# A change to a kernel

A Trainium2 kernel in raw Bass. Each change is traced through the code before it is run; then its result is given, and at the end why.

## The inputs

From the reference program:

~~~python
kernel_name = 'mk_flamingo_gated_d4_seqx_r8_f17b95'
~~~

The reference program's inputs, by name, type and shape:

~~~text
x: float32 [16, 64, 128]
ctx_1024: float32 [16, 64, 128]
mask_BxS_ff1: float32 [16, 64]
mask_BxS2_ik0: int32 [16, 64]
g_xattn: float32 [4]
g_ffn: float32 [4]
L0_ffn_gate_w: float32 [8, 128]
L0_ffn_gate_b: float32 [8]
L0_ffn_w1: float32 [8, 128, 512]
L0_ffn_b1: float32 [8, 512]
L0_ffn_w2: float32 [8, 512, 128]
L0_ffn_b2: float32 [8, 128]
L1_xattn_wq: float32 [128, 128]
L1_xattn_bq: float32 [128]
L1_xattn_wk: float32 [128, 128]
L1_xattn_bk: float32 [128]
L1_xattn_wv: float32 [128, 128]
L1_xattn_bv: float32 [128]
L1_xattn_wo: float32 [128, 128]
L1_xattn_bo: float32 [128]
L1_ffn_Wg: float32 [8, 128]
L1_ffn_W1: float32 [8, 352, 128]
L1_ffn_W2: float32 [8, 128, 352]
L1_ffn_W3: float32 [8, 352, 128]
L2_xattn_Ws: float32 [128, 128]
L2_xattn_W: float32 [128, 128]
L2_xattn_w: float32 [128, 1]
L2_xattn_b: float32 [1, 128]
L2_xattn_Wcw: float32 [1, 128]
L2_xattn_bcw: float32 [1]
L2_xattn_Wcb: float32 [1, 128]
L2_xattn_bcb: float32 [1]
L2_ffn_Wg: float32 [16, 128]
L2_ffn_W1: float32 [16, 128, 128]
L2_ffn_b1: float32 [16, 128]
L2_ffn_W2: float32 [16, 128, 128]
L2_ffn_b2: float32 [16, 128]
L2_ffn_W3: float32 [16, 128, 128]
L2_ffn_b3: float32 [16, 128]
L3_xattn_W_q: float32 [128, 128]
L3_xattn_W_k: float32 [128, 128]
L3_xattn_W_v: float32 [128, 128]
L3_xattn_W_o: float32 [128, 128]
L3_ffn_shared_up: float32 [1, 128, 512]
L3_ffn_shared_down: float32 [1, 512, 128]
L3_ffn_routed_up: float32 [8, 128, 512]
L3_ffn_routed_down: float32 [8, 512, 128]
L3_ffn_router_w: float32 [128, 8]
~~~

## The kernel

This version passes the check below. Parts that the changes do not touch are left out, as marked.

~~~python
import itertools
from contextlib import ExitStack
import numpy as np
import concourse.bass as bass
from concourse import mybir
F32 = mybir.dt.float32
F32R = mybir.dt.float32r
BF16 = mybir.dt.bfloat16
I32 = mybir.dt.int32
ACT = mybir.ActivationFunctionType
ALU = mybir.AluOpType
AX = mybir.AxisListType.X
P = 128
B, S = 16, 64
T = B * S
TILES = T // P
HALF = T // 2
HT = TILES // 2
HEADS, HD = 16, 8
# ... lines 20 to 24 left out
    def __init__(self, layer, experts, hidden, gated, slots, topk, ahead, orders, routed=None):
        self.layer, self.experts, self.gated, self.slots, self.topk, self.ahead = layer, experts, gated, slots, topk, ahead
# ... lines 27 to 50 left out
        at = self.end[self.done(e, t) - 1] + quarters
# ... lines 52 to 58 left out
    def who(self, step, quarters, t=None):
# ... lines 60 to 72 left out
def bcast(ap, dim, count):
    shape = list(ap.shape)
    return ap.unsqueeze(dim).broadcast_to(shape[:dim] + [count] + shape[dim:])
def flamingo(nc, a, out):
    ctx = ExitStack()
    with ctx:
# ... lines 79 to 118 left out
        rope, hmask, rmask, perm = packed["rope"], packed["hmask"], packed["rmask"], packed["perm"]
# ... lines 120 to 134 left out
        gT = sb("gT", [16, T])
# ... lines 136 to 140 left out
        ps = ctx.enter_context(nc.psum_tensor("ps", [P, 8, 512], F32))
        kexp = work[:, 0:4 * T].rearrange("p (b h k) -> p b h k", b=B, h=4)
        q_rows = work[:, 4 * T:6 * T].rearrange("p (r t) -> p r t", r=2)
        s_sub = work[:, 8 * T:10 * T].rearrange("p (r c) -> p r c", r=2)
        p_exp, p_tr = y_g, g_sb
        k_raw = g_sb
        qT, aoT = xc, sq
        SCB = (2, 0)
        DOTS = (6, 5)
# ... lines 150 to 159 stand in the diff
        pairs = work[:, 0:12 * T].rearrange("p (r c) -> p r c", r=6)
        g_all = work[:, 4 * T:12 * T].rearrange("p (e t) -> p e t", e=8)
        g_half = work[:, 4 * T:12 * T].rearrange("p (e t) -> p e t", e=16)
        table = sb("table", [P, 1])
        h_part = [h_act[:, i // 2, (i % 2) * HALF:(i % 2 + 1) * HALF] for i in range(4)]
        h_part += [y_g[:, i // 2, (i % 2) * HALF:(i % 2 + 1) * HALF] for i in range(4)]
        values1 = vblk[0][:].rearrange("p b h c -> p (b h c)")
        h_part += [tile[:, i * HALF:(i + 1) * HALF] for tile, count in ((txt, 2), (kT[0], 2), (values1, 4)) for i in range(count)]
# ... lines 168 to 186 left out
        ln = {k: sem(f"ln_{k}") for k in ("mean", "xc", "sq", "var", "eps", "rstd", "bc", "n", "hi", "lo")}
        pre = {k: sem(f"pre_{k}") for k in ("kv", "scan", "proj", "k", "v", "vcp", "kcp", "txt", "txtcp", "uv", "uvcp", "uv_dram", "uv_in", "wo")}
        at = {k: sem(f"at_{k}") for k in ("q", "qT", "q_rows_lo", "q_rows_hi", "kexp", "sc", "max", "sub", "exp", "tr", "trcp", "pv", "ao", "aot", "aocp", "proj")}
        x2 = {k: sem(f"x2_{k}") for k in ("feat", "fb", "sumA", "sumB", "tanh", "dot", "soft", "exp", "wb", "tw", "d", "bc")}
        once = {k: sem(f"rt_{k}") for k in ("logit", "cur", "e", "w", "gtr", "gT", "rows")}
# ... lines 192 to 199 left out
        def linker(eng, s):
            count = [0]
            def link(ins):
                count[0] += 1
                ins.then_inc(s, 1)
                eng.wait_ge(s, count[0])
            return link
        def half(t):
            return slice(t * HALF, (t + 1) * HALF)
# ... lines 209 to 211 left out
        def nth(m, t=0):
            return m.layer + 1 + (t if m.layer == 2 else m.layer == 3)
# ... lines 214 to 224 left out
        def gates_through(m, e, t):
            return 2 * e + t + 1 if m.gated else e + 1
        def quarter(m, step):
            return m.begin[step] % 4
# ... lines 229 to 234 stand in the diff
        def sum_of(g, features, part=slice(0, 32)):
            b, f = g // 2, (g // 2) % (B // 2) * S + 32 * (g % 2)
            count = part.stop - part.start
            return (pairs[:, g % 6].rearrange("p (f s) -> p f s", s=S)[:, part], bcast(features[:, f + part.start:f + part.stop], 2, S),
                    bcast(txt[:, b * S:(b + 1) * S], 1, count))
# ... lines 240 to 243 left out
        def _(sp):
# ... lines 245 to 248 left out
            def load(m, e):
# ... lines 250 to 253 left out
                dst = w_f32[:, u * m.width:(u + 1) * m.width]
                src = a[f"w{m.layer}"][bass.ds(e, 1)].rearrange("e p w -> (e p) w")
                sp.dma_start(dst, src).then_inc(w_in[m.layer][u], 16)
            def load_up2(g):
                dst = (w_f32 if g < 2 else work)[:, (g % 2) * 8 * P:(g % 2 + 1) * 8 * P].rearrange("p (e w) -> p e w", e=4)
                sp.dma_start(dst, a["w2"][4 * g:4 * g + 4, :, 0:2 * P].rearrange("e p w -> p e w")).then_inc(w2_up_in[g], 16)
            def load_down2(g):
                dst = (w_f32[:, 8 * P:16 * P] if g == 0 else diag[:, :]).rearrange("p (e w) -> p e w", e=8)
                sp.dma_start(dst, a["w2"][8 * g:8 * g + 8, :, 2 * P:3 * P].rearrange("e p w -> p e w")).then_inc(w2_down_in[g], 16)
# ... lines 263 to 271 left out
            for m in MOES:
# ... lines 273 to 310 left out
                sp.wait_ge(once["gT"], nth(m))
                sp.dma_start(g_rows[m.layer], gT[0:m.routed, :]).then_inc(once["rows"], 16)
                sp.wait_ge(once["rows"], 16 * nth(m))
# ... lines 314 to 322 left out
        def _(pe):
            def keep_busy(count, bank):
                for _ in range(count):
                    pe.matmul(ps[:, bank], warm[:, 0:P], warm[:, :], start=True, stop=True)
            def norm_mean(j, t):
                if j:
                    pe.wait_ge(x_done[t], j)
                pe.matmul(ps[:, LNBANK[j, t][0]], cen_w, x[:, half(t)], start=True, stop=True).then_inc(ln["mean"], 1)
            def norm_var(j, t):
                pe.wait_ge(ln["sq"], 2 * j + t + 1)
                for i in range(HT):
                    c = t * HT + i
                    mm = pe.matmul(ps[:, LNBANK[j, t][1], i:i + 1], sq[:, c * P:(c + 1) * P], var_w[:, :], start=True, stop=True)
                mm.then_inc(ln["var"], 1)
            def norm_spread(j, t):
                pe.wait_ge(ln["rstd"], 2 * j + t + 1)
                if LNBANK[j, t][2] == LNBANK[j, t][0]:
                    pe.wait_ge(ln["xc"], 2 * j + t + 1)
                for i in range(HT):
                    c = t * HT + i
                    mm = pe.matmul(ps[:, LNBANK[j, t][2], i * P:(i + 1) * P], rstd[:, c:c + 1].broadcast_to([P, P]), ident, start=True, stop=True)
                mm.then_inc(ln["bc"], 1)
            def logits(m, t):
                E, bank = m.routed, 6 + (t if m.layer == 2 else 0)
                pe.wait_ge(ln["n"], 2 * (2 * m.layer + 1) + t + 1)
                for c in range(t * HT, (t + 1) * HT):
                    mm = pe.matmul(ps[:, bank, c * E:(c + 1) * E], n[:, c * P:(c + 1) * P], wg[m.layer], start=True, stop=True)
                mm.then_inc(once["logit"], 1)
            def norm_rest(j):
# ... lines 352 to 355 left out
                else:
                    keep_busy(2, 7)
                logits(MOES[j // 2], 0)
                norm_var(j, 1)
                pe.wait_ge(ln["xc"], 2 * j + 2)
            def prepare_keys(i, t, r):
                if i == 0 and t == 0:
                    pe.wait_ge(pre["vcp"], r + 1)
                if t == 1 and i == 0:
                    pe.wait_ge(pre["kcp"], r + 1)
                if i == 1:
# ... lines 367 to 373 stand in the diff
                if i == 0 and q >= 2:
                    pe.wait_ge(pre["kcp"], 4)
                    pe.wait_ge(pre["vcp"], q)
# ... lines 377 to 381 left out
                for b in range(4 * q, 4 * q + 4):
                    for h2 in range(2):
                        mm = pe.matmul(ps[h2 * S:(h2 + 1) * S, VBANK[i][q], (b % 4) * P:(b % 4 + 1) * P],
                                       ctxT[:, b * S:(b + 1) * S], w[:, 4], start=True, stop=True)
                mm.then_inc(pre["v"], 1)
# ... lines 387 to 390 left out
            def prepare_weighted():
                pe.wait_ge(x2["fb"], 1)
                for t in range(2):
                    mm = pe.matmul(ps[0:2, t], l2uvpad, ctxT[:, half(t)], start=True, stop=True)
                mm.then_inc(pre["uv"], 1)
            def queries(i, t):
# ... lines 397 to 409 stand in the diff
                for low in range(2):
                    cols = slice(256 * low, 256 * low + 256)
                    for top in range(2):
                        rows = slice(64 * top, 64 * top + 64)
                        for b in range(2):
                            c = p * P + b * S
                            mm = pe.matmul(ps[b * S:(b + 1) * S, SCB[p % 2] + top, cols], q_rows[rows, low, c:c + S],
                                           kexp[rows, 2 * p + b], start=True, stop=True)
                mm.then_inc(at["sc"], 1)
            def attention(i):
                w = (wqk1, wqk3)[i]
                base = PAIRS * i
                def turn(p):
                    g = base + p
                    pe.wait_ge(at["exp"], g + 1)
                    for hp in range(8):
                        if hp % 4 == 0 and g:
                            pe.wait_ge(at["trcp"], 2 * g - 1 + hp // 4)
                        mm = pe.transpose(ps[:, 4 + hp // 4, (hp % 4) * P:(hp % 4 + 1) * P],
                                          p_exp[:, p % 2, hp * P:(hp + 1) * P], ident)
                        if hp % 4 == 3:
                            mm.then_inc(at["tr"], 1)
                def values(p):
# ... lines 433 to 440 stand in the diff
                        for b in range(2):
                            mm = pe.matmul(ps[b * S:(b + 1) * S, 6, hp * 18:(hp + 1) * 18],
                                           p_tr[:, p % 2, hp * P + b * S:hp * P + (b + 1) * S],
                                           vblk[i][:, 2 * p + b, hp], start=True, stop=True)
                    mm.then_inc(at["pv"], 1)
                def turn_out(p):
                    g = base + p
# ... lines 448 to 453 stand in the diff
                    pe.wait_ge(pre["wo"], i + 1)
                    pe.matmul(ps[:, OBANK[t]], w[:, 5], aoT[:, half(t)], start=True, stop=True).then_inc(at["proj"], 1)
                if i == 0:
                    keep_busy(4, 4)
# ... lines 458 to 461 left out
                    keep_busy(2, 4)
                    norm_spread(2, 1)
                else:
                    scores(1, 0)
                    norm_mean(6, 1)
                    scores(1, 1)
                    norm_var(6, 1)
                    keep_busy(2, 4)
# ... lines 470 to 477 stand in the diff
                        project(0)
# ... lines 479 to 485 stand in the diff
                turn_out(PAIRS - 1)
                keep_busy(2, 1)
                project(1)
                keep_busy(2, 1)
# ... lines 490 to 494 left out
            def features(t):
                pe.wait_ge(ln["n"], 2 * 4 + t + 1)
                for bank in sorted({FEAT[t], FEAT_COPY[t]}, reverse=True):
                    pe.matmul(ps[:, bank], l2w[:, 1], n[:, half(t)], start=True, stop=True).then_inc(x2["feat"], 1)
            def mask_dots(t):
                pe.wait_ge(in_pack["mask"], 16)
                pe.wait_ge(consts, 2)
                dots = ps[:, DOTS[t]].rearrange("p (f s) -> p f s", s=S)
                pe.matmul(dots, ident, bcast(mbias[:, 1], 1, 8), start=True, stop=False)
            def pair_sums():
                for g in range(2 * B):
# ... lines 506 to 540 left out
                    for q in range(4):
                        mm = pe.matmul(ps[32 * q:32 * q + 32, DOTS[g // B]], l2pad[:, 31 - g:63 - g],
                                       pairs[:, g % 6, q * 512:(q + 1) * 512], start=False, stop=(g % B == B - 1))
                    mm.then_inc(x2["dot"], 1)
            def moe(m, after={}):
                s, L = mo[m.layer], m.layer
                E = m.routed
# ... lines 548 to 550 left out
                def products(dst, e, lo, size, rows, hi, low, first=True, last=True):
                    passes = [(w_hi, hi), (w_hi, low), (w_lo, hi)]
                    for c, (wt, mv) in enumerate(passes):
                        for i in range(len(dst)):
                            mm = pe.matmul(dst[i], wap(wt, e, lo, size, rows), mv[i],
                                           start=(first and c == 0), stop=(last and c == 2))
                    return mm
                def up(step):
# ... lines 559 to 563 left out
                    if not m.gated:
# ... lines 565 to 568 left out
                        mm = products([ps[0:size, q + i] for i in range(len(halves_of(t)))], e, f, size, P,
# ... lines 570 to 575 left out
                    if L == 2:
                        for i in range(2):
                            hi, lo = (w[:, i * P:(i + 1) * P] for w in (up2_hi(e), up2_lo(e)))
                            dst = ps[:, 2 * sl + i]
                            pe.matmul(dst, hi, n_hi[:, half(t)], start=True, stop=False)
                            pe.matmul(dst, hi, n_lo[:, half(t)], start=False, stop=False)
                            mm = pe.matmul(dst, lo, n_hi[:, half(t)], start=False, stop=True)
                        mm.then_inc(s["hid"], 1)
                        return
                    f, size = m.chunks[k]
                    for i in range(2):
                        mm = products([ps[0:size, 2 * sl + i]], e, i * m.hidden + f, size, P, [n_hi[:, half(t)]], [n_lo[:, half(t)]])
                    mm.then_inc(s["hid"], 1)
                def down(step):
# ... lines 590 to 600 left out
                    if step == m.index(e, t)[0]:
                        if e == 1:
                            pe.wait_ge(once["gT"], nth(m))
# ... lines 604 to 613 left out
                def turn_gates(ts=(0, 1)):
                    pe.wait_ge(once["w"], nth(m, ts[0]))
                    w = route_view("w", E)
                    for t in ts:
                        for c in range(HT):
                            mm = pe.transpose(ps[0:E, 6 + t, c * P:(c + 1) * P], w[:, t * HT + c], ident)
                    mm.then_inc(once["gtr"], 1)
                def out_bias(t):
                    pe.wait_ge(once["gT"], nth(m, t))
                    pe.matmul(ps[:, 4 + t], packed["mb2out"][0:E, :], gT[0:E, half(t)], start=True, stop=False)
                def spread_gate(step):
                    e, _, t = m.steps[step]
                    if step == 1:
                        pe.wait_ge(once["e"], nth(m, 1))
                    if step >= 2:
                        pe.wait_ge(s["scaled"], step - 1)
                    pe.matmul(ps[:, 6 + step % 2], ident[0:E, e:e + 1].broadcast_to([E, P]), gT[0:E, half(t)], start=True, stop=True).then_inc(s["sel"], 1)
                if L == 2:
                    for g in pair_sums():
                        if g == 29:
                            pe.wait_ge(ln["lo"], 2 * L + 1)
                            up(0)
                        if g == 30:
# ... lines 637 to 644 stand in the diff
                    weights_out(1, 1)
                    up(4)
                    norm_mean(5, 1)
                    up(5)
                    norm_var(5, 1)
                    up(6)
                    up(7)
                    norm_spread(5, 1)
                    up(8)
# ... lines 654 to 659 stand in the diff
                    for step in range(12, m.ahead):
                        up(step)
                elif L == 1:
                    pe.wait_ge(ln["lo"], 2 * L + 1)
# ... lines 664 to 668 left out
                    pe.wait_ge(ln["lo"], 2 * L + 2)
                else:
                    pe.wait_ge(ln["lo"], 2 * L + 1)
# ... lines 672 to 680 left out
                    pe.wait_ge(ln["lo"], 2 * L + 2)
                for step in range(m.total):
                    for later in range(m.ahead_of(step - 1), m.ahead_of(step)):
                        up(later)
                    down(step)
                    if L == 2 and step + 2 < SPREAD_BY_PE:
# ... lines 687 to 694 stand in the diff
                        prepare_values(0, 3)
                    if L != 2 and step == 5:
                        if L == 0:
                            pe.wait_ge(pre["vcp"], 4)
# ... lines 699 to 702 left out
            keep_busy(8, 7)
# ... lines 704 to 715 left out
            pe.wait_ge(ln["xc"], 2)
# ... lines 717 to 726 left out
            pe.wait_ge(pre["kcp"], 3)
            logits(MOES[0], 0)
            pe.wait_ge(ln["xc"], 4)
# ... lines 730 to 741 left out
        def _(act):
            def norm_square(j, t):
                act.wait_ge(ln["mean"], 2 * j + t + 1)
                act.activation(sq[:, half(t)], ps[:, LNBANK[j, t][0]], ACT.Square).then_inc(ln["sq"], 1)
            def norm_copy(j, t):
                act.copy(xc[:, half(t)], ps[:, LNBANK[j, t][0]]).then_inc(ln["xc"], 1)
            def norm_high(j, t):
                act.wait_ge(ln["n"], 2 * j + t + 1)
                act.copy(n_hi[:, half(t)], n[:, half(t)]).then_inc(ln["hi"], 1)
# ... lines 751 to 759 left out
            def copy_values(i, q):
# ... lines 761 to 763 left out
                for h2 in range(2):
                    rows = slice(64 * h2, 64 * h2 + 64)
                    src = ps[rows, VBANK[i][q]].rearrange("p (b h c d) -> p (b h) c d", b=4, h=8, c=2)[:, :, h2]
                    dst = vblk[i][rows, 4 * q:4 * q + 4].rearrange("p b h (c d) -> p (b h) c d", c=2)[:, :, h2, 0:8]
                    ins = act.copy(dst, src)
                ins.then_inc(pre["vcp"], 1)
            def copy_keys(i, t, r):
                act.wait_ge(pre["proj"], 4 * i + 2 * t + r + 1)
                dst, src = k_raw[:, r, half(t)], ps[:, KBANK[i][t, r]]
                if i == 0:
                    act.activation(dst, src, ACT.Identity, bias=abias[:, 2 + r:3 + r]).then_inc(pre["kcp"], 1)
                else:
                    act.copy(dst, src).then_inc(pre["kcp"], 1)
# ... lines 777 to 793 left out
            def first_weights(m, piece):
                last = MOES[m.layer - 1]
                if m.layer == 2:
                    act.wait_ge(mo[1]["h_used"], last.done(6))
                    split_hi_up(m, piece)
                    return
                if piece == 0:
# ... lines 801 to 808 stand in the diff
                    low_ready(act, MOES[2], 15, "u")
                src = kT[i][:, half(t)].rearrange("p (b k) -> p b k", k=S)
                ins = act.activation(kexp[:, 8 * t:8 * t + 8, h], src, ACT.Copy, scale=hmask[:, h:h + 1])
                if h == 3:
                    ins.then_inc(at["kexp"], 2)
            def attention(i):
                base = PAIRS * i
                def out_copy(p):
                    act.wait_ge(at["aot"], base + p + 1)
                    if i == 0:
                        ins = act.activation(aoT[:, p * P:(p + 1) * P], ps[:, 7, 0:P], ACT.Identity, bias=abias[:, 6:7])
# ... lines 820 to 822 left out
                if i == 0:
                    query_rows(0, 0)
                norm_square((2, 6)[i], 1)
                norm_copy((2, 6)[i], 1)
                for p in range(PAIRS):
                    act.wait_ge(at["sub"], base + p + 1)
# ... lines 829 to 836 stand in the diff
                        act.wait_ge(at["tr"], 2 * (base + p) + hh + 1)
                        if base + p >= 2:
                            act.wait_ge(at["pv"], base + p - 1)
# ... lines 840 to 851 left out
            def weights_tanh(t):
                act.wait_ge(x2["wb"], t + 1)
                for r in range(2):
                    ins = act.activation(stp[:, 2 + r], stp[:, r], ACT.Tanh, bias=l2b[:, 1 + r:2 + r])
                ins.then_inc(x2["tw"], 1)
            def pair_sums():
# ... lines 858 to 860 left out
                def first_tanh():
                    for part in range(2):
                        act.wait_ge(x2["sumA"], part + 1)
                        dst = pairs[:, 0, 1024 * part:1024 * part + 1024]
# ... lines 865 to 872 left out
                for g in range(1, 2 * B):
# ... lines 874 to 892 left out
                    act.activation(pairs[:, g % 6], pairs[:, g % 6], ACT.Tanh, bias=l2b[:, 0:1]).then_inc(x2["tanh"], 1)
            def first_routing():
                E = MOES[2].routed
                act.wait_ge(once["logit"], 2 * 2 + 1)
                act.activation(route_view("e", E)[:, 0:HT], ps[:, 6, 0:HT * E].rearrange("p (c e) -> p c e", e=E),
                               ACT.Exp, scale=-1.0).then_inc(once["e"], 1)
            def moe(m, after={}):
                s, L = mo[m.layer], m.layer
                E = m.routed
                def routing(t=0):
                    if L == 2:
                        act.wait_ge(once["logit"], 2 * m.layer + t + 1)
                        act.activation(route_view("e", E)[:, t * HT:(t + 1) * HT], ps[:, 6 + t, t * HT * E:(t + 1) * HT * E].rearrange("p (c e) -> p c e", e=E),
                                       ACT.Sigmoid).then_inc(once["e"], 1)
                    else:
                        act.wait_ge(once["cur"], (1, 2, 0, 3)[m.layer])
                        act.activation(route_view("e", E), route_view("cur", E), ACT.Tanh, scale=0.5).then_inc(once["e"], 1)
                def hidden(step):
                    e, k, t = m.steps[step]
                    act.wait_ge(s["hid"], step + 1)
                    if not m.gated:
# ... lines 914 to 916 left out
                        src = ps[:, q] if t is not None else ps[:, q:q + 2].rearrange("p a c -> p (a c)")
                        kw = {"bias": moe_bias[0][:, e, k:k + 1]} if L == 0 else {}
                        act.activation(places(h_act, m, step), src, ACT.Gelu, **kw).then_inc(s["act"], 1)
# ... lines 920 to 926 left out
                def high(step):
# ... lines 928 to 937 left out
                    src = h_part[step % 4][0:size]
                    act.copy(h_hi[0:size, (step % 4) // 2, half(step % 2)], src).then_inc(s["hi"], 1)
                def copy_gates(t=0):
                    act.wait_ge(once["gtr"], nth(m, t))
                    if L == 2:
                        act.copy(gT[0:E, half(t)], ps[0:E, 6 + t]).then_inc(once["gT"], 1)
                    else:
                        act.copy(gT[0:E, :], ps[0:E, 6:8].rearrange("p a c -> p (a c)")).then_inc(once["gT"], 1)
# ... lines 946 to 949 left out
                                split(m, e + m.slots)
                if L == 2:
                    copy_gates(0)
# ... lines 953 to 961 stand in the diff
                    for step in range(2, 5):
                        hidden(step)
                        split_hi_up(m, step + 6)
# ... lines 965 to 977 left out
                    for step in range(11, m.total):
                        hidden(step)
                        if step + 3 < 16:
# ... lines 981 to 988 stand in the diff
                                    expand_keys(1, t, 2 * (step - 23 - 5 * t) + h)
                    load_table(ACT.Exp)
                    norm_square(6, 0)
                    norm_copy(6, 0)
                    query_rows(1, 0)
# ... lines 994 to 1054 left out
        def _(dve):
            link = linker(dve, dve_link)
            def norm_eps(j, t):
                dve.wait_ge(ln["var"], 2 * j + t + 1)
                dve.tensor_scalar(var_eps[:, t * HT:(t + 1) * HT], ps[:, LNBANK[j, t][1], 0:HT], EPS, None, ALU.add).then_inc(ln["eps"], 1)
            def norm_out(j, t):
                dve.wait_ge(ln["bc"], 2 * j + t + 1)
                dve.wait_ge(ln["xc"], 2 * j + t + 1)
                dve.tensor_tensor(n[:, half(t)], xc[:, half(t)], ps[:, LNBANK[j, t][2]], ALU.mult).then_inc(ln["n"], 1)
# ... lines 1064 to 1076 stand in the diff
                if part == 0:
                    dve.wait_ge(pre["kcp"], 4 * i + 2 * t + 2)
                    link(dve.tensor_tensor(dst, by_cos, bcast(rope[:, 2], 1, 8), ALU.mult))
                elif part == 1:
                    link(dve.tensor_tensor(by_sin, by_sin, bcast(rope[:, 3], 1, 8), ALU.mult))
# ... lines 1082 to 1091 stand in the diff
                    g = base + p
                    dve.wait_ge(at["sc"], g + 1)
                    sc = ps[:, SCB[p % 2]:SCB[p % 2] + 2].rearrange("p a (h k) -> p (a h) k", k=S)
                    dve.tensor_reduce(mx[:, p % 2], sc, AX, ALU.max).then_inc(at["max"], 1)
# ... lines 1096 to 1098 left out
                    dve.tensor_tensor(s_sub[:, p % 2].rearrange("p (h k) -> p h k", k=S), sc, bcast(mx[:, p % 2], 2, S),
                                      ALU.subtract).then_inc(at["sub"], 1)
                def output(p):
# ... lines 1102 to 1107 left out
                    dve.tensor_tensor(ao[:, p % 2].rearrange("p (h d) -> p h d", d=HD), o[:, :, 0:HD], bcast(rsum[:, p % 2], 2, HD),
                                      ALU.mult).then_inc(at["ao"], 1)
                def update(t):
                    dve.wait_ge(at["proj"], 2 * i + t + 1)
                    bo = abias[:, 5:6] if i == 0 else 0.0
                    dve.scalar_tensor_tensor(x[:, half(t)], ps[:, OBANK[t]], bo, x[:, half(t)], ALU.add, ALU.add).then_inc(x_done[t], 1)
# ... lines 1114 to 1121 left out
                    soft(1)
                    norm_out(6, 1)
                query_rows(i, 1)
                for p in range(PAIRS):
# ... lines 1126 to 1131 stand in the diff
                update(1)
            t3 = h_act[:, 1, 512:1024].rearrange("p (f s) -> p f s", s=S)
            def dots(t):
                return ps[:, DOTS[t]].rearrange("p (f s) -> p f s", s=S)
            def softmax(t):
                dve.wait_ge(x2["dot"], B * (t + 1))
                link(dve.tensor_reduce(st2[:, 0], dots(t), AX, ALU.max))
                dve.tensor_tensor(dots(t), dots(t), bcast(st2[:, 0], 2, S), ALU.subtract).then_inc(x2["soft"], 1)
            def share(t):
# ... lines 1141 to 1149 stand in the diff
            def scale_rows(t):
                dve.wait_ge(x2["tw"], t + 1)
                rows = slice(t * P // 2, (t + 1) * P // 2)
                link(dve.tensor_scalar(stp[:, 0:2], stp[:, 2:4], tg[:, 2:3], None, ALU.mult))
                for r in range(2):
                    dve.tensor_tensor((diag, sq)[r][:, half(t)].rearrange("p (c f) -> p c f", f=8), bcast(perm[:, rows], 2, 8),
                                      bcast(stp[:, r], 1, P // 2), ALU.mult).then_inc(x2["d"], 1)
            def update(t):
                dve.wait_ge(x2["bc"], 2 * t + 1)
                link(dve.tensor_tensor(ps[:, ROWBANK[t][0]], n[:, half(t)], ps[:, ROWBANK[t][0]], ALU.mult))
                link(dve.tensor_tensor(x[:, half(t)], x[:, half(t)], ps[:, ROWBANK[t][0]], ALU.add))
                dve.wait_ge(x2["bc"], 2 * t + 2)
                dve.tensor_tensor(x[:, half(t)], x[:, half(t)], ps[:, ROWBANK[t][1]], ALU.add).then_inc(x_done[t], 1)
            def pair_sums():
# ... lines 1164 to 1169 left out
                def copy_value(q):
                    dve.wait_ge(pre["v"], 4 + q + 1)
                    for h2 in range(2):
                        rows = slice(64 * h2, 64 * h2 + 64)
                        src = ps[rows, VBANK[1][q]].rearrange("p (b h c d) -> p (b h) c d", b=4, h=8, c=2)[:, :, h2]
                        dst = vblk[1][rows, 4 * q:4 * q + 4].rearrange("p b h (c d) -> p (b h) c d", c=2)[:, :, h2, 0:8]
                        ins = dve.tensor_copy(dst, src)
                    ins.then_inc(pre["vcp"], 1)
                def copy_key(r):
                    dve.wait_ge(pre["proj"], 4 + r + 1)
                    dve.tensor_copy(k_raw[:, r, half(0)], ps[:, KBANK[1][0, r]]).then_inc(pre["kcp"], 1)
                for g in range(2 * B):
                    if g == 0:
                        dve.wait_ge(x2["feat"], 1)
                        dve.wait_ge(pre["txtcp"], 1)
                        for part in range(2):
                            dve.tensor_tensor(*sum_of(0, ps[:, FEAT[0]], slice(16 * part, 16 * part + 16)), ALU.add).then_inc(x2["sumA"], 1)
# ... lines 1187 to 1262 left out
                    link(dve.tensor_tensor(same, same, bcast(packed["before"], 1, c1 - c0), ALU.mult))
# ... lines 1264 to 1296 left out
            def finish(m, e, t):
                s, L = mo[m.layer], m.layer
                yy, xh = ps[:, acc_bank(m, e) + t], x[:, half(t)]
                dst = yy if L == 1 and t == 1 else y_g[:, e % 2, half(t)]
# ... lines 1301 to 1317 left out
            def moe(m, after={}, between={}):
                s, L = mo[m.layer], m.layer
                E = m.routed
# ... lines 1321 to 1328 left out
                def scale(step):
                    h = h_part[step % parts]
                    dve.wait_ge(s["mul"], step + 1)
                    if step < SPREAD_BY_PE:
                        dve.wait_ge(s["sel"], step + 1)
                        dve.tensor_tensor(h, h, ps[:, 6 + step % 2], ALU.mult).then_inc(s["scaled"], 1)
# ... lines 1335 to 1337 left out
                    dve.tensor_tensor(h, h, g_half[:, e], ALU.mult).then_inc(s["scaled"], 1)
                def low(step):
                    dve.wait_ge(s["hi"], step + 1)
                    if m.gated:
                        size = m.chunks[m.steps[step][1]][1]
                        hi, lo = (h[0:size, (step % 4) // 2, half(step % 2)] for h in (h_hi, h_lo))
                        src = h_part[step % parts][0:size]
                    else:
                        hi, lo, src = (places(h, m, step) for h in (h_hi, h_lo, h_act))
                    dve.tensor_tensor(lo, src, hi.bitcast(F32), ALU.subtract).then_inc(s["lo"], 1)
                def gate(e, t=None):
                    acc, toks = acc_bank(m, e), slice(0, T) if t is None else half(t)
                    yy = ps[:, acc:acc + 2].rearrange("p a c -> p (a c)") if t is None else ps[:, acc + t]
                    dst, g = y_g[:, e % 2, toks], g_all[:, e % 8, toks]
                    dve.wait_ge(s["h_used"], m.done(e, t))
                    dve.wait_ge(g_in[e % 8], g_loads(m, e))
                    if L == 0:
                        dve.scalar_tensor_tensor(dst, yy, moe_bias[0][:, e, 4:5], g, ALU.add, ALU.mult).then_inc(s["gate"], 1)
                    else:
                        dve.tensor_tensor(dst, yy, g, ALU.mult).then_inc(s["gate"], 1)
                def accumulate(e):
# ... lines 1359 to 1363 left out
                    dve.tensor_tensor(x[:, :], x[:, :], y_g[:, e % 2], ALU.add).then_inc(s["acc"], 1)
                def differences():
                    lg = ps[:, 6, 0:TILES * E].rearrange("p (c e) -> p c e", e=E)
                    dve.wait_ge(once["logit"], 2 * (m.layer + 1))
# ... lines 1368 to 1371 left out
                    dve.tensor_tensor(route_view("cur", E), lg, bcast(rt_m[:, 3, 0:TILES], 2, E), ALU.subtract).then_inc(once["cur"], 1)
                    dve.wait_ge(once["cur"], (1, 2, 0, 3)[L])
# ... lines 1374 to 1378 left out
                if L == 2:
                    steps = itertools.count()
                    def ahead():
                        product(next(steps))
                    def add(t):
                        dve.wait_ge(s["h_used"], m.last_of(t))
                        dve.tensor_tensor(x[:, half(t)], ps[:, 4 + t], x[:, half(t)], ALU.add).then_inc(x_done[t], 1)
                    norm_out(5, 0)
                    norm_low(5, 0)
                    for part in (route, weigh_chosen):
                        part(m, tiles=(0, HT))
# ... lines 1390 to 1397 stand in the diff
                    update(1)
                    ahead()
                    ahead()
                    norm_eps(5, 1)
                    ahead()
                    ahead()
                    norm_out(5, 1)
                    ahead()
                    norm_low(5, 1)
                    ahead()
                    ahead()
                    rest = lambda: None
                    second = iter([ahead, rest, lambda: (ahead(), scale(0)), ahead, lambda: scale(1), rest, rest, rest])
                    for part in (route, weigh_chosen):
                        part(m, lambda: next(second)(), (HT, TILES))
                    for step in range(2, m.total):
                        if step + 12 < m.total:
                            ahead()
# ... lines 1416 to 1443 left out
                def advance():
# ... lines 1445 to 1453 left out
                    else:
                        low(step)
                        if L == 3 and step == 9:
                            dve.scalar_tensor_tensor(x[:, :], n[:, :], tg[:, 7:8], x[:, :], ALU.mult, ALU.add).then_inc(s["xn"], 1)
# ... lines 1458 to 1589 left out
def constants():
# ... lines 1591 to 1597 left out
    scale = 1.0 / np.sqrt(HD)
# ... lines 1599 to 1601 left out
    c["before"] = np.tile(np.tril(np.ones((4, 4), np.float32), -1).reshape(1, 16), (P, 1))
# ... lines 1603 to 1660 left out
~~~

## The check

Each version is built for the chip and then run in the instruction-level simulator with its race detector on. The run must end, and the outputs must be finite and agree with the reference within bounds. A version can fail by a data race, a semaphore race, a deadlock, NaN or inf, wrong values, a read of memory that it has not written, or a refusal by the build. The simulator fills memory that was never written with NaN and refuses most reads of bytes that still belong to an earlier tile. The race detector takes semaphore waits and drains, with what follows from them, as order. Queue order serves between TensorE's matmuls and transposes, except in the row-tile case below; on another engine it does not order a compute instruction's write after an earlier compute instruction's read, whatever the distance. It also counts as data races, when nothing orders them, two engines on one PSUM bank and 32-partition quadrant, reads included; two matmuls from different row tiles of one tiling mode into one bank and quadrant; and two Pool instructions in which different Q7 cores both read or both write the same 16 partitions, the cores being counted from each operand's start partition. A wait on an engine's compute instruction covers its earlier compute instructions. Most reads of SBUF or PSUM bytes last written under another tensor's name are refused, padding included.

## Change 1, to the kernel above

~~~diff
--- before.py
+++ after.py
@@ -150,10 +150,10 @@
         FEAT = (2, 3)
         FEAT_COPY = (0, 3)
         stp = ps[:, 7, 0:32].rearrange("p (r f) -> p r f", r=4)
-        KBANK = ({(t, r): 6 + r for t in range(2) for r in range(2)}, {(0, 0): 4, (0, 1): 4, (1, 0): 6, (1, 1): 6})
+        KBANK = ({(t, r): 6 + r for t in range(2) for r in range(2)}, {(0, 0): 4, (0, 1): 4, (1, 0): 4, (1, 1): 6})
         VBANK = ((6, 7, 7, 7), (0, 1, 0, 1))
         ROWBANK = ((0, 1), (5, 7))
-        QBANK, OBANK = (0, 6), (3, 7)
+        OBANK = (3, 7)
         LNBANK = {(j, t): (t, 2 + t, 4 + t) for j in range(8) for t in range(2)}
         LNBANK.update({(j, t): (4 + t, 6 + t, 4 + t) for j in (2, 4) for t in range(2)})
         LNBANK.update({(5, 1): (5, 7, 5), (2, 1): (6, 7, 6), (6, 0): (6, 7, 6), (6, 1): (6, 7, 6)})
@@ -229,6 +229,12 @@
         def places(tile, m, step):
             q = quarter(m, step)
             return tile[:, q // 2] if m.steps[step][2] is None else tile[:, q // 2, half(q % 2)]
+        def queries_of(t):
+            return half(0) if t == 0 else slice(HALF + (t - 1) * HALF // 2, HALF + t * HALF // 2)
+        def query_bank(t, r):
+            return ps[:, r] if t == 0 else ps[:, 7, r * HALF // 2:(r + 1) * HALF // 2]
+        def query_part(p):
+            return 0 if p < HT else p // 2 - 1
         def halves_of(t):
             return range(2) if t is None else [t]
         POOL_SUMS = [g for g in range(2, 2 * B) if g % 2 == 0]
@@ -367,7 +373,7 @@
                     if t == 0 and r == 0:
                         pe.wait_ge(pre["txtcp"], 2)
                     else:
-                        pe.wait_ge(pre["kcp"], 4 + 2 * t + r)
+                        pe.wait_ge(pre["kcp"], 4 + (r if t == 0 else 2))
                 pe.matmul(ps[:, KBANK[i][t, r]], (wqk1, wqk3)[i][:, 2 + r], ctxT[:, half(t)], start=True, stop=True).then_inc(pre["proj"], 1)
             def prepare_values(i, q):
                 w = (wqk1, wqk3)[i]
@@ -397,13 +403,16 @@
                 w = (wqk1, wqk3)[i]
                 if t == 0:
                     pe.wait_ge(mo[2 * i]["mul" if i else "act"], MOES[2 * i].total)
-                pe.wait_ge(ln["n"], 2 * (2, 6)[i] + t + 1)
-                pe.matmul(ps[:, QBANK[t]], w[:, 0], n[:, half(t)], start=True, stop=True)
-                pe.matmul(ps[:, QBANK[t] + 1], w[:, 1], n[:, half(t)], start=True, stop=True).then_inc(at["q"], 1)
+                pe.wait_ge(ln["n"], 2 * (2, 6)[i] + min(t, 1) + 1)
+                if t == 2:
+                    pe.wait_ge(at["qT"], 3 * i + 2)
+                for r in range(2):
+                    mm = pe.matmul(query_bank(t, r), w[:, r], n[:, queries_of(t)], start=True, stop=True)
+                mm.then_inc(at["q"], 1)
             def scores(i, p):
                 g = PAIRS * i + p
-                pe.wait_ge(at["q_rows_lo"], 2 * i + p // HT + 1)
-                pe.wait_ge(at["q_rows_hi"], 2 * i + p // HT + 1)
+                pe.wait_ge(at["q_rows_lo"], 3 * i + query_part(p) + 1)
+                pe.wait_ge(at["q_rows_hi"], 3 * i + query_part(p) + 1)
                 if p >= 2:
                     pe.wait_ge(at["sub"], g - 1)
                 pe.wait_ge(at["kexp"], g // 2 + 1)
@@ -433,8 +442,6 @@
                     g = base + p
                     if g:
                         pe.wait_ge(at["ao"], g)
-                    if p == 0:
-                        pe.wait_ge(at["qT"], 2 * i + 2)
                     for hp in range(8):
                         if hp % 4 == 0:
                             pe.wait_ge(at["trcp"], 2 * g + 1 + hp // 4)
@@ -448,6 +455,8 @@
                     pe.wait_ge(at["ao"], g + 1)
                     if g:
                         pe.wait_ge(at["aocp"], g)
+                    if p == 0:
+                        pe.wait_ge(at["qT"], 3 * i + 3)
                     pe.transpose(ps[:, 7, 0:P], ao[:, p % 2], ident).then_inc(at["aot"], 1)
                 def project(t):
                     pe.wait_ge(at["aocp"], base + HT * (t + 1))
@@ -470,8 +479,10 @@
                     norm_spread(6, 1)
                 for p in range(PAIRS):
                     turn(p)
-                    if p == 0:
-                        queries(i, 1)
+                    if p < 2:
+                        queries(i, 1 + p)
+                    if p == 2:
+                        turn_out(0)
                     if p + 2 < PAIRS:
                         scores(i, p + 2)
                     if p == PAIRS - 2:
@@ -479,7 +490,7 @@
                     if p == PAIRS - 1:
                         norm_mean((3, 7)[i], 0)
                     values(p)
-                    if p:
+                    if p >= 2:
                         turn_out(p - 1)
                 norm_var((3, 7)[i], 0)
                 keep_busy(4, 1)
@@ -637,8 +648,12 @@
                             pe.wait_ge(x2["sumA"], own_sums(2 * B - 1))
                             up(1)
                     turn_gates((0,))
-                    keep_busy(14, 4)
+                    prepare_keys(1, 1, 0)
+                    pe.wait_ge(once["gT"], nth(m))
+                    prepare_keys(1, 1, 1)
+                    keep_busy(6, 3)
                     up(2)
+                    pe.wait_ge(pre["kcp"], 7)
                     out_bias(0)
                     up(3)
                     weights_out(1, 0)
@@ -654,6 +669,7 @@
                     up(9)
                     logits(m, 1)
                     up(10)
+                    pe.wait_ge(pre["kcp"], 8)
                     spread_gate(0)
                     up(11)
                     spread_gate(1)
@@ -687,8 +703,6 @@
                         spread_gate(step + 2)
                     if L == 2 and step == SPREAD_BY_PE:
                         turn_gates((1,))
-                    if L == 2 and step in (5, 8):
-                        prepare_keys(1, 1, (step - 5) // 3)
                     if L == 2 and step == SPREAD_BY_PE + 4:
                         out_bias(1)
                     if L == 0 and step == 0:
@@ -801,8 +815,8 @@
                     act.wait_ge(mo[m.layer - 1]["h_used"], last.total)
                 (split_hi_up, split_hi_down)[piece % 2](m, piece // 2)
             def query_rows(i, t):
-                act.wait_ge(at["qT"], 2 * i + t + 1)
-                act.activation(q_rows[:, 1, half(t)], qT[:, half(t)], ACT.Copy, scale=rmask[:, 1:2]).then_inc(at["q_rows_hi"], 1)
+                act.wait_ge(at["qT"], 3 * i + t + 1)
+                act.activation(q_rows[:, 1, queries_of(t)], qT[:, queries_of(t)], ACT.Copy, scale=rmask[:, 1:2]).then_inc(at["q_rows_hi"], 1)
             def expand_keys(i, t, h):
                 act.wait_ge(pre["k"], 2 * i + t + 1)
                 if i == 1:
@@ -829,8 +843,8 @@
                     if base + p >= 2:
                         act.wait_ge(at["tr"], 2 * (base + p) - 2)
                     act.activation(p_exp[:, p % 2], s_sub[:, p % 2], ACT.Exp).then_inc(at["exp"], 1)
-                    if p == 1:
-                        query_rows(i, 1)
+                    if p in (1, 2):
+                        query_rows(i, p)
                     if p >= 2:
                         out_copy(p - 2)
                     for hh in range(2):
@@ -953,9 +967,11 @@
                     softmax_exp(1)
                     load_table(ACT.Silu)
                     hidden(0)
+                    copy_keys(1, 1, 0)
                     for e in range(4, 6):
                         split_hi_up(m, e)
                     hidden(1)
+                    copy_keys(1, 1, 1)
                     weights_tanh(1)
                     for e in range(6, 8):
                         split_hi_up(m, e)
@@ -981,8 +997,6 @@
                             split_hi_up(m, step + 3)
                         if step == 18:
                             copy_gates(1)
-                        if step in (19, 22):
-                            copy_keys(1, 1, (step - 19) // 3)
                         for t in range(2):
                             if step - 23 - 5 * t in (0, 1):
                                 for h in range(2):
@@ -1064,13 +1078,14 @@
             def norm_low(j, t):
                 dve.wait_ge(ln["hi"], 2 * (j // 2) + t + 1)
                 dve.tensor_tensor(n_lo[:, half(t)], n[:, half(t)], n_hi[:, half(t)].bitcast(F32), ALU.subtract).then_inc(ln["lo"], 1)
-            def rotate(dst, t, banks, tab, bias):
-                v = dst[:, half(t)].rearrange("p (b s) -> p b s", s=S)
-                tmp = ps[:, banks + 1].rearrange("p (b s) -> p b s", s=S)
+            def rotate(dst, t, tab, bias):
+                count = (queries_of(t).stop - queries_of(t).start) // S
+                v = dst[:, queries_of(t)].rearrange("p (b s) -> p b s", s=S)
+                src, tmp = (query_bank(t, r).rearrange("p (b s) -> p b s", s=S) for r in range(2))
                 b0 = abias[:, bias:bias + 1] if bias is not None else 0.0
                 b1 = abias[:, bias + 1:bias + 2] if bias is not None else 0.0
-                dve.scalar_tensor_tensor(v, ps[:, banks].rearrange("p (b s) -> p b s", s=S), b0, bcast(rope[:, tab], 1, 8), ALU.add, ALU.mult)
-                link(dve.scalar_tensor_tensor(tmp, tmp, b1, bcast(rope[:, tab + 1], 1, 8), ALU.add, ALU.mult))
+                dve.scalar_tensor_tensor(v, src, b0, bcast(rope[:, tab], 1, count), ALU.add, ALU.mult)
+                link(dve.scalar_tensor_tensor(tmp, tmp, b1, bcast(rope[:, tab + 1], 1, count), ALU.add, ALU.mult))
                 return dve.tensor_tensor(v, v, tmp, ALU.add)
             def turn_keys(i, t, part):
                 dst, by_cos, by_sin = (v[:, half(t)].rearrange("p (b s) -> p b s", s=S) for v in (kT[i], k_raw[:, 0], k_raw[:, 1]))
@@ -1082,10 +1097,10 @@
                 else:
                     dve.tensor_tensor(dst, dst, by_sin, ALU.add).then_inc(pre["k"], 1)
             def query_rows(i, t):
-                dve.wait_ge(at["q"], 2 * i + t + 1)
-                rotate(qT, t, QBANK[t], 0, 0 if i == 0 else None).then_inc(at["qT"], 1)
-                dve.wait_ge(at["qT"], 2 * i + t + 1)
-                dve.tensor_scalar(q_rows[:, 0, half(t)], qT[:, half(t)], rmask[:, 0:1], None, ALU.mult).then_inc(at["q_rows_lo"], 1)
+                dve.wait_ge(at["q"], 3 * i + t + 1)
+                rotate(qT, t, 0, 0 if i == 0 else None).then_inc(at["qT"], 1)
+                dve.wait_ge(at["qT"], 3 * i + t + 1)
+                dve.tensor_scalar(q_rows[:, 0, queries_of(t)], qT[:, queries_of(t)], rmask[:, 0:1], None, ALU.mult).then_inc(at["q_rows_lo"], 1)
             def attention(i):
                 base = PAIRS * i
                 def soft(p):
@@ -1126,6 +1141,8 @@
                     if p + 2 < PAIRS:
                         soft(p + 2)
                     output(p)
+                    if p == 0:
+                        query_rows(i, 2)
                     if p == PAIRS - 2:
                         update(0)
                 norm_eps((3, 7)[i], 0)
@@ -1141,9 +1158,11 @@
                 dve.wait_ge(x2["exp"], t + 1)
                 link(dve.tensor_reduce(st2[:, 0], dots(t), AX, ALU.add))
                 link(dve.reciprocal(st2[:, 1], st2[:, 0]))
-            def weigh(t):
+            def weigh(t, between=lambda: None):
                 dve.wait_ge(pre["uv_in"], 128)
                 for r in range(2):
+                    if r == 1:
+                        between()
                     link(dve.tensor_tensor(t3, dots(t), bcast(uv[:, r], 1, 8), ALU.mult))
                     link(dve.tensor_reduce(stp[:, r], t3, AX, ALU.add))
                 dve.tensor_tensor(stp[:, 0:2], stp[:, 0:2], bcast(st2[:, 1], 1, 2), ALU.mult).then_inc(x2["wb"], 1)
@@ -1390,8 +1409,7 @@
                     softmax(1)
                     share(1)
                     ahead()
-                    weigh(1)
-                    ahead()
+                    weigh(1, ahead)
                     scale_rows(1)
                     ahead()
                     ahead()
~~~

### Trace

1. Hunks in order.
- KBANK[1]: key (1,0) moves from bank 6 to bank 4. QBANK goes.
- New `queries_of`, `query_bank` and `query_part`: second-half queries become two 256-column parts, both in bank 7.
- `prepare_keys` for i=1, t=1 waits kcp 6 for both r.
- `queries` and `scores` count three parts per layer. `values` loses its qT wait, and `turn_out` gains one at p=0.
- PE attention loop: `queries(i, 1 + p)` for p<2, and `turn_out(0)` moves to p=2.
- MoE 2 on PE: `prepare_keys(1,1,*)` and `keep_busy(6, 3)` replace `keep_busy(14, 4)`. New waits are gT before `prepare_keys(1,1,1)`, kcp 7 before `out_bias(0)` and kcp 8 before `spread_gate(0)`. The old step 5/8 calls go.
- ACT: `query_rows` at p 1 and 2. `copy_keys(1,1,*)` go after `hidden(0)` and `hidden(1)`.
- DVE: `rotate`, `query_rows` and `weigh(1, ahead)`.

2. Query parts. `queries_of(1)` is 512:768 (pairs 4, 5) and `queries_of(2)` is 768:1024 (pairs 6, 7). `query_part` gives 0 for p<4, then 4//2-1=1 for 4 and 5, and 2 for 6 and 7. Layer 1 counts from 3. The mapping is exact.

3. Does the second part overwrite bank 7 while DVE rotates the first? `queries(i,2)` waits `at["qT"], 3 * i + 2`. That increment sits on the last `tensor_tensor(v, v, tmp)`, the final reader of bank 7 for part 1. Columns r*256 are disjoint and each matmul has start and stop, so cleared bits harm nothing.

4. `rotate` at t=1: v, src and tmp are [128,4,64] and the rope broadcast has count 4. Each instruction has one tensor input in PSUM (src, or tmp) and one in SBUF. The link before the last add waits on both earlier writes. Legal.

5. `values(0)` lost its qT wait. It writes bank 6, which queries no longer touch. The earlier bank 6 user is LN (2,1) or (6,1), whose reader `norm_out` increments ln n. PE waits on that count in `queries(i,1)` (`min(t, 1) + 1`) before `values(0)`. `turn_out(0)` writes bank 7 only after qT 3*i+3, when part 2 is rotated.

6. Can the attention loop lock? PE at p=0: turn(0), queries 1, scores(2), values(0). DVE: soft(2), output(0), then `query_rows(i,2)` awaiting q 3. PE at p=1: turn(1) needs exp 2, which ACT gives at p=1 before its `query_rows(i,1)`; then queries 2. At p=2, turn(2) needs exp 3, issued by ACT ahead of `query_rows(i,2)` and `out_copy(0)`. `turn_out(0)` needs ao 1 and qT 3, both due. scores(4) needs q_rows part 1, written at ACT p=1. Later trips have the old order. No cycle; DVE lines 1102-1107 are not shown.

7. New key matmuls. `prepare_keys(1,1,0)` writes bank 4 after kcp 6, when `copy_key` has emptied it. The LN (5,0) spread in bank 4 was read by `norm_out(5,0)`, ahead of `route` and so of the `once["w"]` wait in `turn_gates((0,))`. `out_bias(0)` waits kcp 7. `prepare_keys(1,1,1)` writes bank 6 after the gT wait, when `copy_gates(0)` has read it. `spread_gate(0)` waits kcp 8. These are ordered.

8. ACT order is copy_gates(0), softmax_exp(1), hidden(0), copy_keys r=0, hidden(1), copy_keys r=1. The proj counts needed are 4+2+0+1=7 and 8, and PE supplies both before `up(2)`. `weigh(1, ahead)` runs a product whose hidden(1) precedes `weights_tanh(1)`. No lock here either.

9. `keep_busy(6, 3)` does `pe.matmul(ps[:, bank], ..., start=True, stop=True)` six times, a full write of bank 3. What lives there? `up` for L==2 writes `dst = ps[:, 2 * sl + i]`, i in 0, 1. The lines setting sl are left out. Printed lines still narrow it: accumulators are `ps[:, 4 + t]` and gates `ps[:, 6 + t]`, leaving banks 0 to 3, hence two slots. FEAT[1] is bank 3, read by the pair sums for the second half. `up(0)` is issued at g=29, and `up(1)` alone first waits `x2["sumA"], own_sums(2 * B - 1)`. That fits up(0) in 0, 1 and up(1) in 2, 3. With the slots exchanged, bank 3 would hold up(0) instead.

10. Is the up product consumed before `keep_busy(6, 3)`? PE waits between are once w in `turn_gates`, kcp 6, gT, kcp 6. gT comes from `copy_gates(0)`, which ACT issues before softmax_exp(1), hidden(0) and hidden(1). kcp 6 is from the earlier DVE `copy_key`. None follows hidden(1) or DVE's product(1); the wait for kcp 7, after hidden(0), stands after `keep_busy` and `up(2)`.

11. The other direction: might the readers be held behind `keep_busy`? hidden(1) waits `s["hid"]` 2, raised by up(1). ACT's preceding copy_keys r=0 waits proj 7, raised by `prepare_keys(1,1,0)`, before `keep_busy`. Proj 8 is also before it. No semaphore is raised by `keep_busy`. So the PE writes to bank 3 and the read of the up product in bank 3 by ACT or DVE are unordered. The PSUM page of the Trainium skill says a TensorE write and a VectorE or ScalarE access on one bank and quadrant at once collide, so a semaphore must guard each bank.

12. The old filler wrote bank 4, idle at that point, so it had no such reader. Besides the race, the matmuls come after up(1) in TensorE program order, so the filler would replace a product still wanted and the values would be wrong as well.

13. Ranking: the attention split and key moves close on printed waits. The filler in bank 3 lands on a live up product with no ordering wait, and the detector should report this before any output is compared. The residual doubt is the unseen slot formula. The forecast is a data race on PSUM bank 3.

Verdict before the run: it fails with a data race (chance of passing: 17 in 100).

### Result

The version failed with a data race.

~~~text
PsumBankConflict: PSUM bank conflict (core 0): DVE READ(ps) and the earlier PE WRITE(ps) both use PSUM bank 3, partitions 0-31, and nothing orders them: the earlier instruction is PE instruction #1478 and engine DVE is only synchronized with PE instructions through #1471.
Prior Instruction I-2158 :  PE Matmult out=[dt.float32@ps_set+1536:[[4096, 128], [1, 512]]] in=[dt.bfloat16@warm_set:[[512, 128], [1, 512]], dt.bfloat16@warm_set:[[512, 128], [1, 128]]] start_tensor_calc=True stop_tensor_calc=True tile_size=(128, 128) tile_position=(0, 0) 
Current Instruction I-5876 : DVE TensorScalarPtr wait:S[m2_act]>=2 out=[dt.float32@h_act_set+512:[[2048, 128], [1, 512]]] in=[dt.float32@ps_set+1536:[[4096, 128], [1, 512]], dt.float32@p_rest_set+1271:[[1428, 128], [1, 1]], dt.float32@h_act_set+512:[[2048, 128], [1, 512]]] op0=AluOpType.add reverse0=False op1=AluOpType.mult reverse1=False apply_transpose=False is_tensor_scalar_addr=False is_scalar_tensor_tensor=True is_tensor_tensor_scan=False negate_second_output=False  update:S[m2_mul]++1
~~~

## Trying a fix

Steps 9 to 11 found it: PE #1478 is a `keep_busy(6, 3)` matmul; the DVE read, waiting `m2_act` >= 2, is the product of step 1, and DVE knows PE only through #1471. The filler needs an idle bank: bank 4 before `prepare_keys(1, 1, 0)`, where the old filler stood.

~~~diff
--- before.py
+++ after.py
@@ -649,8 +649,8 @@
                             up(1)
                     turn_gates((0,))
+                    keep_busy(6, 4)
                     prepare_keys(1, 1, 0)
                     pe.wait_ge(once["gT"], nth(m))
                     prepare_keys(1, 1, 1)
-                    keep_busy(6, 3)
                     up(2)
                     pe.wait_ge(pre["kcp"], 7)
~~~

The filler now stands where `keep_busy(14, 4)` passed, after `turn_gates((0,))`, in bank 4, which is read out by then. The key matmul follows in queue order and restarts the bank, so no filler value survives. No semaphore count changes. The remaining risk is a second fault: the earlier `copy_keys` writes into `g_sb`, whose other users stand partly in left-out lines, or the three-part queries. The printed waits there look sufficient. Chance of passing: 77 in 100.

The patched version passed the check.

The run confirms that moving the filler closes the race and that the rest of the change passes beside it; no hunk was tested alone, and the patched version was not run on a chip. The patch cures the fault: no filler write reaches the unread product, and no wait is added. It gives up the filler's place between `prepare_keys(1, 1, 1)` and `up(2)`. That bank 4 is read out when the filler starts rests partly on left-out lines, where `once["w"]` is raised; `keep_busy(14, 4)` passed at the same place.

## Why change 1 failed

The PSUM page of the Trainium skill decides: a TensorE write and a VectorE access on one bank and quadrant must be semaphore-guarded. Before the change, `keep_busy(14, 4)` kept this filler off the bank of the unread product. A chip could go wrong too: where the two accesses overlap, the page gives a collision error and wrong data, and the filler can overwrite a product not yet read.

The trace in hindsight. Steps 9 to 11 decided it and hold. Step 10 lists only the printed waits: the matmuls of the last two pair sums, g=30 and g=31, also follow `up(1)`, and any waits of theirs are in left-out lines. Recounted: `copy_keys` waits 4+2+0+1 = 7 and 8; both new key matmuls wait kcp 4+2 = 6; the layer-0 `ln["n"]` wait for the later query parts is 2·2+1+1 = 6.

Step 9 inferred two slots, since the lines that set `sl` are left out. The message settles bank 3 as an operand of the step-1 product and names DVE as its reader, which also closes step 11's "ACT or DVE" for the reported pair.

Step 12's second fault, "the filler would replace a product still wanted", shares this cause; the failing run ended at the race, so wrong values were not observed. The patched version has no filler in bank 3 at this place. It leaves the attention and key moves of steps 2 to 8 as the change made them, and they passed with it.

To carry over. When a filler matmul is moved or given another PSUM bank, list the values still wanted in that bank and every ACT or DVE access to it in the quadrants that the filler writes. For each access that must come first, find a PE wait before the filler that follows it; each later access must wait for the filler or for a later PE matmul, transpose or drain.
